# A change to a kernel

A Trainium2 kernel in Tile. Each change is traced through the code before it is run; then its result is given, and at the end why.

## The inputs

The reference program's inputs, by name, type and shape:

~~~text
L0_attn_x: float32 [32, 256, 128]
L0_attn_norm_gamma: float32 [128]
L0_attn_norm_beta: float32 [128]
L0_attn_in_w: float32 [128, 768]
L0_attn_in_b: float32 [768]
L0_attn_conv_w: float32 [256, 1, 3]
L0_attn_conv_b: float32 [256]
L0_attn_A_log: float32 [256, 64]
L0_attn_B_p: float32 [256, 64]
L0_attn_C_p: float32 [256, 64]
L0_attn_D_p: float32 [256]
L0_attn_out_w: float32 [256, 128]
L0_attn_out_b: float32 [128]
L0_ffn_gate_w: float32 [16, 128]
L0_ffn_Wg: float32 [16, 256, 128]
L0_ffn_Wu: float32 [16, 256, 128]
L0_ffn_Wd: float32 [16, 128, 256]
L0_ffn_Ws_g: float32 [256, 128]
L0_ffn_Ws_u: float32 [256, 128]
L0_ffn_Ws_d: float32 [128, 256]
L1_attn_qkv_w: float32 [128, 384]
L1_attn_qkv_b: float32 [384]
L1_attn_gate_w: float32 [128, 128]
L1_attn_gate_b: float32 [128]
L1_attn_ln_g: float32 [128]
L1_attn_ln_b: float32 [128]
L1_ffn_gate_w: float32 [128, 8]
L1_ffn_gate_b: float32 [8]
L1_ffn_w1: float32 [8, 128, 512]
L1_ffn_b1: float32 [8, 512]
L1_ffn_w2: float32 [8, 512, 128]
L1_ffn_b2: float32 [8, 128]
L1_ffn_ws1: float32 [128, 512]
L1_ffn_bs1: float32 [512]
L1_ffn_ws2: float32 [512, 128]
L1_ffn_bs2: float32 [128]
L2_attn_W_dq: float32 [128, 32]
L2_attn_W_uq: float32 [32, 128]
L2_attn_W_dkv: float32 [128, 32]
L2_attn_W_uk: float32 [32, 128]
L2_attn_W_uv: float32 [32, 128]
L2_attn_W_o: float32 [128, 128]
L2_ffn_base_W: float32 [128, 128]
L2_ffn_base_b: float32 [128]
L2_ffn_shared_A: float32 [16, 128]
L2_ffn_shared_B: float32 [128, 16]
L2_ffn_routed_A: float32 [6, 16, 128]
L2_ffn_routed_B: float32 [6, 128, 16]
L2_ffn_router_W: float32 [6, 128]
L2_ffn_router_b: float32 [6]
L3_attn_W_in: float32 [128, 128]
L3_attn_b_in: float32 [128]
L3_attn_W_out: float32 [128, 128]
L3_attn_b_out: float32 [128]
L3_attn_decay: float32 []
L3_attn_mix: float32 []
L3_ffn_in_proj_w: float32 [384, 128]
L3_ffn_in_proj_b: float32 [384]
L3_ffn_out_proj_w: float32 [128, 128]
L3_ffn_out_proj_b: float32 [128]
L3_ffn_ln1_g: float32 [128]
L3_ffn_ln1_b: float32 [128]
L3_ffn_ln2_g: float32 [128]
L3_ffn_ln2_b: float32 [128]
L3_ffn_w_group: float32 [128, 4]
L3_ffn_b_group: float32 [4]
L3_ffn_w_expert: float32 [4, 128, 2]
L3_ffn_b_expert: float32 [4, 2]
L3_ffn_w1: float32 [8, 128, 256]
L3_ffn_b1: float32 [8, 256]
L3_ffn_w2: float32 [8, 256, 128]
L3_ffn_b2: float32 [8, 128]
~~~

## The kernel

This version passes the check below. Parts that the changes do not touch are left out, as marked.

~~~python
import itertools
from contextlib import ExitStack
import numpy as np
import concourse.bass as bass
import concourse.tile as tile
from concourse import mybir
from concourse.masks import make_identity
F32 = mybir.dt.float32
BF16 = mybir.dt.bfloat16
F32R = mybir.dt.float32r
AF = mybir.ActivationFunctionType
ALU = mybir.AluOpType
# ... lines 13 to 16 left out
NB, SEQ, D = 32, 256, 128
NT = NB * SEQ // P
# ... lines 19 to 155 left out
        self.nc.vector.tensor_scalar(m, m, count - 0.5, None, ALU.is_lt)
        return m
    def to_channels(self, dst, pp, wk, stats, affine=None):
        nc = self.nc
        for blk in range(NBLK):
            xn = wk.tile([P, 4, D], F32, name="xn")
            for i in range(4):
                self.normed(xn[:, i, :], 4 * blk + i, *stats)
            t = pp.tile([P, 512], F32, name="t")
            self.transpose4(t, xn)
            if affine is None:
                nc.scalar.copy(dst[:, blk, :], t)
            else:
                nc.scalar.activation(
                    dst[:, blk, :], t, AF.Identity, bias=affine[1], scale=affine[0]
                )
class Norm:
    def __init__(self, K, pool, tag, double):
        self.nc, self.n = K.nc, 2 if double else 1
        self.st = pool.tile([P, NT, 6], F32, name=f"st_{tag}")
        self.mean, self.dif, self.m2 = (
            pool.tile([P, NT], F32, name=f"{n}_{tag}") for n in ("mean", "dif", "m2")
        )
        self.v, self.t, self.u, self.root = (
            pool.tile([P, self.n, NT], F32, name=f"{n}_{tag}") for n in ("v", "t", "u", "r")
        )
        self.r = self.root[:, 0, :]
        if double:
            self.r2 = self.root[:, 1, :]
    def take(self, src, lo, hi):
        for j in range(lo, hi):
            self.nc.vector.bn_stats(self.st[:, j, :], src[:, j, :])
    def close(self, lo, hi):
        for _ in self.steps(lo, hi):
            pass
    def steps(self, lo, hi):
        nc = self.nc
        st = self.st[:, lo:hi, :]
        mean, dif, m2 = (a[:, lo:hi] for a in (self.mean, self.dif, self.m2))
        v, t, u, r = (a[:, :, lo:hi] for a in (self.v, self.t, self.u, self.root))
        nc.vector.tensor_add(mean, st[:, :, 1], st[:, :, 4])
        yield
        nc.vector.tensor_scalar_mul(mean, mean, 0.5)
        yield
        nc.vector.tensor_sub(dif, st[:, :, 1], st[:, :, 4])
        yield
        nc.vector.tensor_mul(dif, dif, dif)
        yield
        nc.vector.tensor_add(m2, st[:, :, 2], st[:, :, 5])
        yield
        nc.vector.scalar_tensor_tensor(m2, dif, D / 4.0, m2, ALU.mult, ALU.add)
        yield
        nc.vector.tensor_scalar(v[:, 0], m2, 1.0 / D, LN_EPS, ALU.mult, ALU.add)
        yield
        if self.n == 2:
            nc.vector.tensor_scalar(
                v[:, 1], m2, (1.0 + LN_EPS) / D, LN_EPS**2, ALU.mult, ALU.add
            )
            yield
        ri, ti, vi = (a.bitcast(mybir.dt.int32) for a in (r, t, v))
        nc.vector.tensor_scalar(ti, vi, 1, None, ALU.logical_shift_right)
        yield
        nc.vector.tensor_scalar(ri, ti, -1.0, float(0x5F3759DF), ALU.mult, ALU.add)
        yield
        nc.vector.tensor_mul(t, r, r)
        yield
        nc.vector.tensor_mul(t, t, v)
        yield
        nc.vector.tensor_scalar(u, t, 0.375, -1.25, ALU.mult, ALU.add)
        yield
        nc.vector.tensor_mul(u, u, t)
        yield
        nc.vector.scalar_tensor_tensor(r, u, 1.875, r, ALU.add, ALU.mult)
        yield
        nc.vector.tensor_mul(t, r, r)
        yield
        nc.vector.tensor_mul(t, t, v)
        yield
        nc.vector.tensor_scalar(t, t, -0.5, 1.5, ALU.mult, ALU.add)
        yield
# ... lines 236 to 242 stand in the diff
        self.groups = ranks * NT * P // self.GROUP + self.NE
        self.count = self.NE * self.ROOM
        dram = K.pool(es, tag + "slots", 1, DRAM)
        self.rows = dram.tile([self.count, self.WIDE], F32, name=f"{tag}_rows")
        self.back = dram.tile([self.count + ranks * NT * P, D], F32, name=f"{tag}_back")
    def fill(self, pool):
        nc = self.K.nc
        n = 6
        blank = [pool.tile([P, n, self.WIDE], F32, name=f"blank{i}") for i in range(2)]
        for t in blank:
            nc.gpsimd.memset(t, 0.0)
        rows = self.rows.rearrange("(c p n) w -> c p n w", p=P, n=n)
        for i in range(self.count // P // n):
            t = blank[i % 2]
            nc.gpsimd.iota(
                t[:, :, D], pattern=[[1, n]], base=i * n * P, channel_multiplier=n,
                allow_small_or_imprecise_dtypes=True,
            )
            nc.gpsimd.dma_start(rows[i], t)
    def begin(self, pool, most):
        nc = self.K.nc
        self.every = pool.tile([P, P], BF16, name="every")
        self.first = pool.tile([P, P], BF16, name="first")
        nc.gpsimd.memset(self.every, 1.0)
        nc.gpsimd.affine_select(
            out=self.first, in_=self.every, pattern=[[1, P]], compare_op=ALU.is_gt, fill=0.0,
            base=0, channel_multiplier=-1,
        )
        self.go_on = pool.tile([P, self.NE, most], F32, name="go_on")
        nc.gpsimd.memset(self.go_on, 1.0)
        nc.gpsimd.memset(self.go_on[:, :, 0:1], 0.0)
        self.seen = pool.tile([P, self.NE], F32, name="seen")
        self.floor = pool.tile([P, self.NE], F32, name="floor")
        for t in (self.seen, self.floor):
            nc.gpsimd.iota(
                t, pattern=[[self.ROOM, self.NE]], base=0, channel_multiplier=0,
                allow_small_or_imprecise_dtypes=True,
            )
        n = NT * P // self.GROUP
        self.steps = pool.tile([P, n], F32, name="steps")
        nc.gpsimd.iota(
            self.steps, pattern=[[self.GROUP, n]], base=0, channel_multiplier=0,
            allow_small_or_imprecise_dtypes=True,
        )
        self.number = pool.tile([1, self.groups], F32, name="number")
        nc.gpsimd.iota(
            self.number, pattern=[[1, self.groups]], base=0, channel_multiplier=0,
            allow_small_or_imprecise_dtypes=True,
        )
    def belongs(self, row, j, n, rank):
        self.K.nc.gpsimd.iota(
            row[:, j : j + n, D], pattern=[[P, n]], base=self.count + (rank * NT + j) * P,
            channel_multiplier=1, allow_small_or_imprecise_dtypes=True,
        )
    def places(self, pool, bank, picks, out):
        NE = self.NE
        nc = self.K.nc
        n, most = picks[0].shape[1], self.go_on.shape[2]
        def new(name, dtype=F32):
            return pool.tile([P, NE * most], dtype, name=name)[:, 0 : NE * n]
        taken = new("taken", BF16).rearrange("p (e n) -> p e n", e=NE)
        turned = [m.rearrange("p n e -> p e n") for m in picks]
        if len(picks) == 1:
            nc.vector.tensor_copy(taken, turned[0])
        else:
            nc.vector.tensor_add(taken, *turned)
        yield
        yield "PE"
        t = bank()
        before, total = (
            (t[:, i, 0 : NE * n] if len(t.shape) == 3 else t[:, i * NE * n : (i + 1) * NE * n])
            .rearrange("p (e n) -> p e n", e=NE)
            for i in range(2)
        )
        nc.tensor.matmul(before, self.first, taken, start=True, stop=True)
        nc.tensor.matmul(total, self.every, taken, start=True, stop=True)
        sums = new("sums").rearrange("p (e n) -> p e n", e=NE)
        if n == most:
            nc.vector.tensor_tensor_scan(
                sums.rearrange("p e n -> p (e n)"), self.go_on.rearrange("p e n -> p (e n)"),
                total.rearrange("p e n -> p (e n)"), 0.0, ALU.mult, ALU.add,
            )
        else:
            for e in range(NE):
                nc.vector.tensor_tensor_scan(
                    sums[:, e, :], self.go_on[:, e, 0:n], total[:, e, :], 0.0, ALU.mult, ALU.add
                )
        slot = new("slot").rearrange("p (e n) -> p e n", e=NE)
        nc.vector.tensor_sub(slot, sums, total)
        nc.vector.tensor_add(slot, slot, before)
        yield
        nc.vector.tensor_add(slot, slot, self.seen.unsqueeze(2).to_broadcast([P, NE, n]))
        nc.vector.tensor_add(self.seen, self.seen, sums[:, :, n - 1])
        yield
        for m, u in zip(picks, out):
            mine = new("mine").rearrange("p (n e) -> p n e", e=NE)
            s = pool.tile([P, most], F32, name="place")[:, 0:n]
            nc.vector.tensor_mul(mine, m, slot.rearrange("p e n -> p n e"))
            yield
            nc.vector.tensor_reduce(s, mine, axis=AX.X, op=ALU.add)
            yield
            nc.vector.tensor_copy(u, s)
            yield
    def finish(self, pool, long, expert, start):
        NE, G, n = self.NE, self.GROUP, self.groups
        nc = self.K.nc
        most = NT * P // G
        count = pool.tile([P, NE], F32, name="count")
        nc.vector.tensor_sub(count, self.seen, self.floor)
        over = pool.tile([P, NE, most], F32, name="over")
        nc.vector.tensor_tensor(
            over, count.unsqueeze(2).to_broadcast([P, NE, most]),
            self.steps.unsqueeze(1).to_broadcast([P, NE, most]), ALU.is_gt,
        )
        need = pool.tile([P, NE], F32, name="need")
        nc.vector.tensor_reduce(need, over, axis=AX.X, op=ALU.add)
        end = pool.tile([P, NE], F32, name="end")
        nc.vector.tensor_tensor_scan(end, self.every[:, 0:NE], need, 0.0, ALU.mult, ALU.add)
        past = pool.tile([1, n, NE - 1], F32, name="past")
        nc.vector.tensor_tensor(
            past, self.number.unsqueeze(2).to_broadcast([1, n, NE - 1]),
            end[0:1, 0 : NE - 1].unsqueeze(1).to_broadcast([1, n, NE - 1]), ALU.is_ge,
        )
        which = pool.tile([1, n], F32, name="which")
        nc.vector.tensor_reduce(which, past, axis=AX.X, op=ALU.add)
        nc.vector.tensor_scalar(expert, which, float(long), None, ALU.mult)
        nc.vector.tensor_mul(
            past, past, need[0:1, 0 : NE - 1].unsqueeze(1).to_broadcast([1, n, NE - 1])
        )
        mine = pool.tile([1, n], F32, name="mine_of")
        nc.vector.tensor_reduce(mine, past, axis=AX.X, op=ALU.add)
        nc.vector.tensor_sub(mine, self.number, mine)
# ... lines 375 to 378 left out
        self.K.tc.declare_no_dep(ins, group=key, reason="rows that differ")
        self.K.tc.add_to_no_dep_group(key, ins)
    def send(self, slot, row):
        i = self.K.nc.gpsimd.indirect_dma_start(
            self.rows, bass.IndirectOffsetOnAxis(ap=slot, axis=0), row, None
        )
        self.free(self.tag + "send", i.ins)
    def result(self, place, row):
        i = self.K.nc.gpsimd.indirect_dma_start(
            self.back, bass.IndirectOffsetOnAxis(ap=place, axis=0), row, None
        )
        self.free(self.tag + "result", i.ins)
    def experts(self, w_all, expert, start, F, act):
        K, tag = self.K, self.tag
        nc = K.nc
        N, FC = self.GROUP // P, F // P
# ... lines 395 to 397 left out
        with ExitStack() as ps:
# ... lines 399 to 404 left out
            def fetch(g):
                at = nc.sync.value_load(
                    start[0:1, g : g + 1], min_val=0, max_val=self.count - self.GROUP
                )
                xs = gp.tile([P, N, self.WIDE], F32, name="xs")
                nc.sync.dma_start(
                    xs, self.rows[bass.ds(at, self.GROUP)].rearrange("(n p) w -> p n w", p=P)
# ... lines 412 to 472 left out
def l0_attn(K):
# ... lines 474 to 476 left out
    with ExitStack() as es:
# ... lines 478 to 512 left out
        for n in range(3):
            for row, t in ((0, 0), (2, SEQ - 1)):
                nc.gpsimd.affine_select(
                    out=valid, in_=valid, pattern=[[1, SEQ]], compare_op=ALU.not_equal, fill=0.0,
                    base=-(4 * n + row) * SEQ - t, channel_multiplier=SEQ,
# ... lines 518 to 605 left out
        py = K.pool(es, "a0py", 2, PSUM)
# ... lines 607 to 755 left out
    NE, CAP, F = 16, 32, 256
# ... lines 757 to 1001 left out
                        nc.scalar.activation(h[:, c, :], g, AF.Gelu)
                        nc.vector.tensor_mul(h[:, c, :], h[:, c, :], u)
                    if late:
                        lower(*late)
                    late = (e, hb, h)
                    if hb == 0 and e + 2 < NE:
                        experts.append(expert(e + 2))
            lower(*late)
        norm = K.next_norm()
        with ExitStack() as ps:
            bw = K.pool(ps, "f0b", 3)
            pt = K.pool(ps, "f0bt", 3, PSUM)
            po = K.pool(ps, "f0bo", 3, PSUM)
            def turn(b):
                t = pt.tile([P, 4, D], F32, name="t")
                put = bw.tile([P, 4, SEQ], F32, name="put")
                for g in range(4):
                    nc.tensor.transpose(
                        t[:, g, :], xs[:, g, b].rearrange("p a s -> p (a s)"), K.ident
                    )
                at, score = (tab[:, b // 8, k, b % 8, :] for k in range(2))
                nc.vector.tensor_tensor(
                    put, pos.unsqueeze(1).to_broadcast([P, 4, SEQ]),
                    at.unsqueeze(2).to_broadcast([P, 4, SEQ]), ALU.is_equal,
                )
                eo = bw.tile([P, 4, D], F32, name="eo")
                for g in range(4):
                    nc.scalar.activation(eo[:, g, :], t[:, g, :], AF.Copy, scale=score[:, g : g + 1])
                return put, eo
            def give(b, put, eo):
                o = po.tile([P, 2, D], F32, name="o")
                for h in range(2):
                    for g in range(4):
                        nc.tensor.matmul(
                            o[:, h, :], put[:, g, h * P : (h + 1) * P], eo[:, g, :],
                            start=g == 0, stop=g == 3,
                        )
                xb = K.x[:, 2 * b : 2 * b + 2, :]
                nc.vector.tensor_add(xb, xb, o)
            def sums(b):
                norm.take(K.x, 2 * b, 2 * b + 2)
                if b % 16 == 15:
                    norm.close(2 * b - 30, 2 * b + 2)
            late = []
            for b in range(NB + 2):
                if b < NB:
                    late.append((b, *turn(b)))
                if 0 < b <= NB:
                    give(*late.pop(0))
                if b > 1:
                    sums(b - 2)
def layer1(K):
    nc, ins = K.nc, K.ins
    NE, F = 8, 512
    FC, CHUNK = F // P, 16
    LONG = 2 * F + FC + D
    S = K.slots1
    before, after = K.norm_of_x, K.next_norm()
    def numbers(w, e, eng):
        eng.dma_start(w[:, 0:F], ins["f1_w1"][e])
        eng.dma_start(
            w[:, F : 2 * F].rearrange("p (c d) -> p c d", c=FC),
            ins["f1_w2"][e].rearrange("(c p) d -> p c d", p=P),
        )
        eng.dma_start(w[:, 2 * F : 2 * F + FC], ins["f1_b1"][:, e * FC : (e + 1) * FC])
    with ExitStack() as es:
        sp = K.pool(es, "l1", 1)
        xnT = sp.tile([P, NBLK, 512], F32, name="xnT")
        row = sp.tile([P, NT, S.WIDE], F32, name="row")
        weight = sp.tile([P, NT], F32, name="weight")
        nmr = sp.tile([P, NT], F32, name="nmr")
        expert = sp.tile([1, S.groups], mybir.dt.int32, name="expert")
        start = sp.tile([1, S.groups], mybir.dt.int32, name="start")
        b2 = sp.tile([3, NE + 1, D], BF16, name="b2")
        w = K.load(sp, "a1_w")
        wq, wkk, wv, wg = (w[:, i * D : (i + 1) * D] for i in range(4))
        cols = K.load(sp, "a1_cols")
        bq, bk, bg, gamma, beta = (cols[:, i : i + 1] for i in range(5))
        gate_w = K.load(sp, "f1_gate_w")
        gate_b = K.load_bcast(sp, "f1_gate_b", NE)
        shared = sp.tile([P, LONG], F32, name="shared")
        numbers(shared, NE, nc.sync)
        S.begin(sp, CHUNK)
        order = sp.tile([P, NE], F32, name="order")
        nc.gpsimd.iota(
            order, pattern=[[-1, NE]], base=NE, channel_multiplier=0,
            allow_small_or_imprecise_dtypes=True,
        )
        with ExitStack() as bs:
            bp = K.pool(bs, "l1b", 1)
            K.second_biases(bp, b2, "f1_b2")
            bv = sp.tile([3, D], BF16, name="bv")
            nc.vector.tensor_copy(
                bv, K.split(bp, K.load_rows(bp, "a1_bv"), K.parts(bp, 3), "bv")
            )
        three = S.every[0:3, :]
        tri = K.causal(sp)
        mask = sp.tile([P, 3, P], F32, name="mask")
        nc.gpsimd.memset(mask, 1.0)
        nc.gpsimd.tensor_copy(mask[:, 0, :], tri)
        nc.gpsimd.tensor_copy(mask[:, 2, :], tri)
        nbq = sp.tile([P, 1], F32, name="nbq")
        nc.vector.tensor_scalar_mul(nbq, bq, -1.0)
        rw = K.pool(es, "l1r", 1)
        lw = K.pool(es, "l1l", 2)
        active, ready, turned, logits, hold = [], [], [], {}, {}
        def settle(lo):
            hi = lo + CHUNK
            for _ in after.steps(lo, hi):
                yield
            nc.vector.scalar_tensor_tensor(
                nmr[:, lo:hi], after.mean[:, lo:hi], -1.0, after.r[:, lo:hi], ALU.mult, ALU.mult
            )
            yield
            for j in range(lo, hi):
                nc.scalar.activation(
                    row[:, j, 0:D], K.x[:, j, :], AF.Identity, bias=nmr[:, j : j + 1],
                    scale=after.r[:, j : j + 1],
                )
                if j % 4 == 3:
                    ready.append(j // 4)
                yield
        def gate(pt, pl):
            count = [g for g in active if hold.get(g[1])][:1]
            new = ready.pop(0) if ready else None
            old = turned.pop() if turned else None
            if new is not None:
                t = pt.tile([P, 512], F32, name="t")
                K.transpose4(t, row[:, 4 * new : 4 * new + 4, 0:D])
            if count or old is not None:
                u = pl.tile([P, 512], F32, name="u")
            if old is not None:
                out = u[:, 0 : 4 * NE].rearrange("p (n e) -> p n e", n=4)
                for i in range(4):
                    nc.tensor.matmul(
                        out[:, i, :], xnT[:, old, i * P : (i + 1) * P], gate_w, start=True,
                        stop=True,
                    )
            if new is not None:
                nc.scalar.copy(xnT[:, new, :], t)
                turned.append(new)
            if old is not None:
                lo, at = 4 * old // CHUNK * CHUNK, 4 * old % CHUNK
                if at == 0:
                    logits[lo] = lw.tile([P, CHUNK, NE], F32, name="lg")
                nc.vector.tensor_add(
                    logits[lo][:, at : at + 4, :], out,
                    gate_b.unsqueeze(1).to_broadcast([P, 4, NE]),
                )
                if at == CHUNK - 4:
                    active.append((choose(lo), lo))
            for g in count:
                hold[g[1]] = u[:, 256:512]
                go(g)
        def choose(lo):
            n, hi = CHUNK, lo + CHUNK
            lg = logits.pop(lo)
            def new(name, *shape):
                return rw.tile([P, n, *shape], F32, name=name)
            def wide(t):
                return t.unsqueeze(2).to_broadcast([P, n, NE])
            eq, best = new("eq", NE), new("best")
            tops, picks = [], []
            for i in range(2):
                m, pick = new(f"m{i}"), new(f"pick{i}", NE)
                nc.vector.tensor_reduce(m, lg, axis=AX.X, op=ALU.max)
# ... lines 1168 to 1186 left out
            yield from S.places(rw, lambda: hold.pop(lo), picks, slots)
# ... lines 1188 to 1190 left out
            w0 = row[:, lo:hi, D + 1]
# ... lines 1192 to 1195 left out
            for i in range(2):
                S.belongs(row, lo, n, i)
                if i == 1:
                    nc.gpsimd.tensor_copy(w0, weight[:, lo:hi])
                for j in range(lo, hi):
                    S.send(slots[i][:, j - lo : j - lo + 1], row[:, j, :])
# ... lines 1202 to 1323 left out
        with ExitStack() as ps:
# ... lines 1325 to 1354 left out
            ):
# ... lines 1356 to 1363 left out
                S.finish(rw, LONG, expert, start)
        qs.close()
        S.experts(w_all, expert, start, F, AF.Gelu)
HEADS, HD = 16, 8
# ... lines 1368 to 1373 left out
def attention(K, es, tag, rows, wq, wk, wv, qb, kb, wo, bias, dst, causal, more=None):
# ... lines 1375 to 1465 left out
        for i, (bias, to) in enumerate(((qb, qs[b % RING]), (kb, keys[b % RING]))):
# ... lines 1467 to 1526 left out
    def lower(b):
# ... lines 1528 to 1533 left out
        row = wp.tile([2 * HEADS, SEQ], F32R, name="row")
        nc.vector.tensor_copy(row, t.rearrange("n h q -> n (h q)"))
        for i in range(2):
            for j in range(2):
                r = i * HEADS + j * PAIRS
                at = 64 * j + TOP + i
                nc.sync.dma_start(
                    qs[b % RING][at : at + 1].bitcast(F32), row[r : r + PAIRS].bitcast(F32)
# ... lines 1542 to 1618 left out
        before = b - 1 if 1 <= b <= NB else None
# ... lines 1620 to 1645 left out
    with K.tc.manual_schedule(engines={nc.tensor.engine, nc.scalar.engine, nc.vector.engine}):
# ... lines 1647 to 1676 left out
        norm, after = K.norms
# ... lines 1678 to 1722 left out
    NE, R, CHUNK = 6, 16, 16
# ... lines 1724 to 1924 left out
        with K.tc.manual_schedule(engines={nc.tensor.engine, nc.scalar.engine, nc.vector.engine}):
# ... lines 1926 to 1933 left out
def l3_ffn(K):
    nc, ins = K.nc, K.ins
    NG, NE, F = 4, 8, 256
    FC, CHUNK = F // P, 8
    S = K.slots3
    LONG = 2 * F + FC + D
    with ExitStack() as es:
        sp = K.pool(es, "f3", 1)
        row = sp.tile([P, NT, S.WIDE], F32, name="y")
        y = row[:, :, 0:D]
        b2 = sp.tile([3, NE, D], BF16, name="b2")
        expert = sp.tile([1, S.groups], mybir.dt.int32, name="expert")
        start = sp.tile([1, S.groups], mybir.dt.int32, name="start")
        S.begin(sp, CHUNK)
        ln = K.load_bcast(sp, "f3_ln", 4 * D).rearrange("p (n d) -> p n d", n=4)
        after, first = K.norms
# ... lines 1950 to 1952 left out
        with ExitStack() as ps:
# ... lines 1954 to 2050 left out
            def choose(lo):
# ... lines 2052 to 2065 left out
                nc.vector.tensor_reduce(m, e, axis=AX.X, op=ALU.max)
                yield
                nc.vector.tensor_tensor(
                    best, e, m.unsqueeze(2).to_broadcast([P, n, NG]), ALU.is_equal
                )
                yield
                nc.vector.tensor_mul(best, best, order.unsqueeze(1).to_broadcast([P, n, NG]))
                yield
                nc.vector.tensor_reduce(m, best, axis=AX.X, op=ALU.max)
                yield
                nc.vector.tensor_tensor(
                    best, best, m.unsqueeze(2).to_broadcast([P, n, NG]), ALU.is_equal
                )
                yield
                both = new("both", 2, NG)
                nc.vector.tensor_mul(
                    both, le.rearrange("p n (g e) -> p n e g", e=2),
                    best.unsqueeze(2).to_broadcast([P, n, 2, NG]),
                )
                yield
                two = new("two", 2)
                nc.vector.tensor_reduce(two, both, axis=AX.X, op=ALU.add)
                yield
                high, low = new("high"), new("low")
                nc.vector.tensor_tensor(high, two[:, :, 0], two[:, :, 1], ALU.max)
                nc.vector.tensor_tensor(low, two[:, :, 0], two[:, :, 1], ALU.min)
                yield
                nc.vector.tensor_sub(low, low, high)
                nc.scalar.activation(low, low, AF.Exp)
                later = new("later")
                nc.vector.tensor_tensor(later, two[:, :, 1], two[:, :, 0], ALU.is_gt)
                yield
                pick = new("pick", NG, 2)
                nc.vector.tensor_mul(
                    pick[:, :, :, 1], best, later.unsqueeze(2).to_broadcast([P, n, NG])
                )
                nc.vector.scalar_tensor_tensor(low, low, 1.0, sum_g, ALU.add, ALU.mult)
                yield
                nc.vector.tensor_sub(pick[:, :, :, 0], best, pick[:, :, :, 1])
                nc.vector.reciprocal(row[:, lo:hi, D + 1], low)
                yield
                slot = lw.tile([P, n], mybir.dt.uint32, name="slot")
                yield from S.places(
                    rw, lambda: hold.pop(lo), [pick.rearrange("p n g e -> p n (g e)")], [slot]
                )
                for j in range(lo, hi):
                    S.send(slot[:, j - lo : j - lo + 1], row[:, j, :])
                    yield
            def go(g):
                before = [a for a in active if a[1] is not None][:1]
                if hold.get(g[1]) is True or (g[1] is not None and g not in before):
                    return
                word = next(g[0], g)
                if word is g:
                    active.remove(g)
                elif word == "PE":
                    hold[g[1]] = True
            def more(t, bank):
                if t is None:
                    while active or pairs or turned:
                        gate(bank)
                        for g in list(active):
                            go(g)
                    return
                b, p = t // PAIRS - 1, t % PAIRS
                for _ in range(2):
                    next(entering, None)
                if p == 7 and 0 <= b < NB:
                    after.take(y, 2 * b, 2 * b + 2)
                    two = K.x[:, 2 * b : 2 * b + 2, :]
                    nc.gpsimd.tensor_add(two, two, spread(2, 3))
                    if (2 * b + 2) % CHUNK == 0:
                        active.append((settle(2 * b + 2 - CHUNK), None))
                if p == 1 or t >= NB * PAIRS:
                    gate(bank)
                for g in list(active):
                    go(g)
            run = attention(
                K, ps, "f3", rows, wq, wk, wv, qb, kb, wo, bias, y, False, more
            )
            next(run)
            yield row.rearrange("p n w -> p (n w)"), itertools.islice(run, 3 * RING)
            S.belongs(row, 0, NT, 0)
            lw = K.pool(ps, "f3lw", 2)
            rw = K.pool(ps, "f3rw", 1)
            for _ in run:
                pass
        with ExitStack() as ps:
            w_all = K.pool(ps, "f3wa", 1).tile([P, NE, LONG], F32, name="w_all")
            for e in range(NE):
                nc.sync.dma_start(w_all[:, e, 0:F], ins["f3_w1"][e])
                nc.sync.dma_start(
                    w_all[:, e, F : 2 * F].rearrange("p (c d) -> p c d", c=FC),
                    ins["f3_w2"][e].rearrange("(c p) d -> p c d", p=P),
                )
            nc.sync.dma_start(
                w_all[:, :, 2 * F : 2 * F + FC], ins["f3_b1"].rearrange("p (e c) -> p e c", c=FC)
            )
            nc.scalar.copy(w_all[0:3, :, 2 * F + FC :], b2)
            S.finish(K.pool(ps, "f3n", 1), LONG, expert, start)
            S.experts(w_all, expert, start, F, AF.Relu)
        dst = K.out.rearrange("(j p) d -> p j d", p=P)
        with ExitStack() as ps:
            ps.enter_context(K.tc.manual_schedule(engines={nc.scalar.engine, nc.vector.engine}))
            bp = K.pool(ps, "f3b", 4)
            last = first
            def join(i):
                t = S.results(bp, 0, i)
                nc.vector.tensor_add(y[:, i : i + 8, :], y[:, i : i + 8, :], t)
                last.take(y, i, i + 8)
            def close(lo, hi):
                last.close(lo, hi)
                nc.vector.scalar_tensor_tensor(
                    nmr[:, lo:hi], last.mean[:, lo:hi], -1.0, last.r[:, lo:hi], ALU.mult, ALU.mult
                )
                for j in range(lo, hi):
                    nc.scalar.activation(
                        y[:, j, :], y[:, j, :], AF.Identity, bias=nmr[:, j : j + 1],
                        scale=last.r[:, j : j + 1],
                    )
            def end(i):
                s = slice(i, i + 4)
                nc.vector.tensor_mul(y[:, s, :], y[:, s, :], spread(4, 2))
                nc.gpsimd.tensor_add(K.x[:, s, :], K.x[:, s, :], y[:, s, :])
                nc.sync.dma_start(dst[:, s, :], K.x[:, s, :])
            for q in range(5):
                if q < 4:
                    for i in (16 * q, 16 * q + 8):
                        join(i)
                    close(16 * q, 16 * q + 16)
                if q:
                    for i in range(16 * q - 16, 16 * q, 4):
                        end(i)
def build(tc, ins, out):
    with ExitStack() as es:
        K = Ctx(tc, ins, es)
        K.out = out
        K.slots1 = Slots(K, es, "f1", 2)
        K.slots3 = Slots(K, es, "f3", 1)
        for stage in (l0_attn, l0_ffn, layer1, l2_attn):
            stage(K)
        last = l3_ffn(K)
        middle(K, *next(last))
        for _ in last:
            pass
def layout(i):
    def col(*vs):
        return np.ascontiguousarray(
            np.concatenate([np.asarray(v).reshape(-1, P).T for v in vs], axis=1)
        )
    def row(v):
        return np.asarray(v).reshape(1, -1)
    L = {"x": np.asarray(i["L0_attn_x"]).reshape(NB * SEQ, D)}
    a = {k[8:]: np.asarray(v) for k, v in i.items() if k.startswith("L0_attn_")}
    L["a0_in_w"] = a["in_w"]
    L["a0_in_bu"] = row(a["in_b"][:256])
    L["a0_cols"] = col(a["norm_gamma"], a["norm_beta"], a["in_b"][256:])
    L["a0_D"] = a["D_p"].reshape(-1, 4).T
    L["a0_conv_w"] = a["conv_w"][:, 0, :].T
    L["a0_conv_b"] = row(a["conv_b"])
    for n, v in (("A", a["A_log"]), ("B", a["B_p"]), ("C", a["C_p"])):
        L["a0_" + n] = v.reshape(2, P, -1).transpose(0, 2, 1).reshape(P, P)
    L["a0_out_w"], L["a0_out_b"] = a["out_w"], row(a["out_b"])
    a = {k[7:]: np.asarray(v) for k, v in i.items() if k.startswith("L0_ffn_")}
    L["f0_gate_w"] = a["gate_w"].T
    L["f0_wsg"], L["f0_wsu"], L["f0_wsd"] = a["Ws_g"].T, a["Ws_u"].T, a["Ws_d"].T
# ... lines 2232 to 2236 left out
    L["a1_bv"] = row(a["qkv_b"][256:])
    a = {k[7:]: np.asarray(v) for k, v in i.items() if k.startswith("L1_ffn_")}
    L["f1_gate_w"], L["f1_gate_b"] = a["gate_w"], row(a["gate_b"])
# ... lines 2240 to 2242 left out
    L["f1_b2"] = np.concatenate([a["b2"], row(a["bs2"])])
# ... lines 2244 to 2254 left out
    L["f2_up"] = np.concatenate(
        [a["shared_B"].T, a["routed_B"].transpose(0, 2, 1).reshape(-1, D), row(a["base_b"])]
    )
    L["f2_router_w"], L["f2_router_b"] = a["router_W"].T, row(a["router_b"])
    a = {k[8:]: np.asarray(v) for k, v in i.items() if k.startswith("L3_attn_")}
    L["a3_w_in"], L["a3_w_out"] = a["W_in"].T, a["W_out"].T
    L["a3_b_in"], L["a3_b_out"] = col(a["b_in"]), row(a["b_out"])
    L["a3_dm"] = row(np.stack([a["decay"], a["mix"]]))
    a = {k[7:]: np.asarray(v) for k, v in i.items() if k.startswith("L3_ffn_")}
    w, b = a["in_proj_w"].T, row(a["in_proj_b"])
# ... lines 2265 to 2268 left out
    L["f3_wo"], L["f3_bo"] = a["out_proj_w"].T, row(a["out_proj_b"])
    L["f3_ln"] = row(np.stack([a["ln1_g"], a["ln1_b"], a["ln2_g"], a["ln2_b"]]))
# ... lines 2271 to 2273 left out
    L["f3_gate_b"] = row(np.concatenate([a["b_group"], a["b_expert"].reshape(-1)]))
# ... lines 2275 to 2291 left out
~~~

## The check

Each version is built for the chip and then run in the instruction-level simulator with its race detector on. The run must end, and the outputs must be finite and agree with the reference within bounds. A version can fail by a data race, a semaphore race, a deadlock, NaN or inf, wrong values, a read of memory that it has not written, or a refusal by the build. The simulator fills memory that was never written with NaN and refuses most reads of bytes that still belong to an earlier tile. Tile gives a tile its slot at its first write; tiles of one tag take their slots in the order in which the code first writes them, while other ready work may be reordered; a deadlock over slots is found when the kernel is built.

## Change 1, to the kernel above

~~~diff
--- before.py
+++ after.py
@@ -236,7 +236,7 @@
         nc.vector.tensor_mul(r, r, t)
         yield
 class Slots:
-    GROUP, WIDE, NE = 256, D + 2, 8
+    GROUP, WIDE, NE = 256, D + 16, 8
     ROOM = NT * P + GROUP
     def __init__(self, K, es, tag, ranks):
         self.K, self.tag, self.ranks = K, tag, ranks
~~~

### Trace

1. The diff has one hunk: `WIDE` goes from `D + 2` (130) to `D + 16` (144). Through it change the DRAM tile `{tag}_rows`, the two `blank` tiles, `row` in `layer1` and in `l3_ffn` (`[P, NT, S.WIDE]`), the `xs` tile in `fetch`, and the flat view that `l3_ffn` yields. `GROUP`, `NE` and `ROOM` stay.

2. Constants. NT = 32·256/128 = 64, ROOM = 64·128 + 256 = 8448, and count = 8·8448 = 67584. In `fill`, 67584/128/6 = 88 trips exactly, so the view `"(c p n) w -> c p n w"` divides whatever w is. A `rows[i]` block and its `blank` tile are both [128, 6, 144].

3. Does `fill` leave new columns unwritten? `nc.gpsimd.memset(t, 0.0)` covers the whole tile, 144 columns of each n, and the iota then sets column 128. Trips 0, 44 and 87 each send 144 written columns. The DRAM slots therefore start with zeros in columns 129..143; this place closes by the memset.

4. Shapes of the indirect DMAs. `send` moves `row[:, j, :]`, now [128, 144], into `self.rows`, whose rows have 144 elements, 576 bytes. Source and destination widths agree, and the slot index counts rows on axis 0. `back` is [.., D] and unchanged. `fetch` reads `bass.ds(at, 256)` as "(n p) w -> p n w" into `xs` [P, 2, 144], which matches too.

5. Who writes each column of `row` in `layer1`? For chunk lo = 0, hi = 16: `settle` writes `row[:, j, 0:D]`, columns 0..127. `S.belongs(row, lo, n, i)` writes `row[:, j : j + n, D]`, column 128. `nc.gpsimd.tensor_copy(w0, weight[:, lo:hi])` writes `row[:, lo:hi, D + 1]`, column 129. For the middle chunk lo = 32 and the last chunk lo = 48 the same three writers apply.

6. Is there a writer for columns 130..143? The tile is made by `sp.tile([P, NT, S.WIDE], F32, name="row")` with no memset printed. `K.transpose4` only reads `row[:, ..., 0:D]`. Lines 1188 to 1190 and 1192 to 1195 are left out; the printed lines around them concern the slots and `w0`. On the unchanged width of 130, columns 0..129 were the entire row, so the three writers covered it exactly; nothing needed to touch anything beyond.

7. Who reads them? `S.send(slots[i][:, j - lo : j - lo + 1], row[:, j, :])` takes the whole last dimension. With j = 0 that is 144 elements per partition, of which 14 (56 bytes) have had no write since `row` got its slot. Those bytes hold either NaN fill or data of a tile from `l0_attn` or `l0_ffn`, as `row` comes from a pool opened after those stages. Tile's dependencies cannot help, because no write exists to wait for.

8. Could the contents be harmless? The values would go to columns 130..143 of a slot, and expert work that uses only 0..129 would ignore them; lines 412 to 472 are not shown. Harmless use does not remove the read itself, which the check refuses.

9. The `l3_ffn` row. `y = row[:, :, 0:D]`, `S.belongs(row, 0, NT, 0)` writes column D, and `nc.vector.reciprocal(row[:, lo:hi, D + 1], low)` writes D + 1. The `send` again takes `row[:, j, :]`. The tile is first yielded flat, now 9216 elements per partition instead of 8320, to `middle`, whose body is left out; it may write some of those bytes. The `layer1` case comes earlier in any event.

10. Space. Each `row` grows by 64·14·4 = 3584 bytes per partition, to 36864; `blank` grows by 336 bytes for each tile and `xs` by 112 for each buffer. The total cannot be formed, as many tiles sit in left-out lines. The Trainium skill's SBUF page puts the usable space near 208 KiB per partition. A refusal for space is thus possible but not shown.

11. Ordering. No instruction, semaphore or pool tag is added. The sends remain in their no-dependency group and target distinct rows; with 576-byte rows they still do not overlap, so no race arises from width.

12. Weighing. The first certain fault on every schedule is the first `send` in `layer1`, which reads 14 columns per partition with no printed writer. A build refusal for 3584 extra bytes would come earlier but rests on an unseen total; NaN reported on the way is the nearer alternative name for the same bytes. The forecast is a read of memory not written or still another tile's.

Verdict before the run: it reads memory that it has not written, or goes out of bounds (chance of passing: 6 in 100).

### Result

The version read memory that it had not written, or went out of bounds.

~~~text
RuntimeError: Attempt to read data for sbuf tensor row_6018 (id: 611) accessed memory that's potentially conflicting with
  - xs_3404 (line 801, 
~~~

## Trying a fix

Steps 6 and 7 found this fault. The message's `row_6018` is likely the `layer1` tile; `xs_3404`, line 801, belongs to `l0_ffn`, and the text is cut after it. Both `row` tiles need columns 130 to 143 written before `send`, including step 9's tile in `l3_ffn`.

~~~diff
--- before.py
+++ after.py
@@ -1103,4 +1103,5 @@
         nbq = sp.tile([P, 1], F32, name="nbq")
         nc.vector.tensor_scalar_mul(nbq, bq, -1.0)
+        nc.gpsimd.memset(row[:, :, D + 2 :], 0.0)
         rw = K.pool(es, "l1r", 1)
         lw = K.pool(es, "l1l", 2)
@@ -2146,4 +2147,5 @@
             next(run)
             yield row.rearrange("p n w -> p (n w)"), itertools.islice(run, 3 * RING)
+            nc.gpsimd.memset(row[:, :, D + 2 :], 0.0)
             S.belongs(row, 0, NT, 0)
             lw = K.pool(ps, "f3lw", 2)
~~~

Each memset writes the 14 added columns of all 64 rows before any `send`, so all 144 sent elements are written, and Tile makes the first write wait for the earlier tiles. In `l3_ffn` it follows `middle`, which uses the bytes first. No space is added. The risks are the earlier first write of `row` in `layer1`, which could disturb slot order, and left-out consumers of the wider `xs`; both seem small. Chance of passing: 85 in 100.

The patched version passed the check.

The pass confirms that the two memsets together remove the refused read, and that the earlier first write of `row` in `layer1` caused no deadlock; the patched version was not run on a chip. It cures the fault and keeps the full width, at the cost of two added Pool writes. Neither hunk was tested alone. Whether `middle` uses the added bytes of the `l3_ffn` tile, as the try says, and whether that tile needed its own memset, rests on the body of `middle`, which is left out. Whether the zeros change any result that a chip would give rests on the left-out lines of `experts`: if nothing there uses the added columns, the memsets change only what those columns hold.

## Why change 1 failed

A tile that is filled column by column but sent whole needs a writer for each of its columns before the send. The check sets this rule: it refuses most reads of bytes that still belong to an earlier tile. At a width of 130 the writers of columns 0 to 129 covered the row exactly, which protected `S.send` before the change.

On a chip the leftovers would be copied into DRAM columns 130 to 143. Whether anything uses them there lies in the left-out lines of `experts`, so harm is unclear and not run.

The trace in hindsight. The forecast was right, and steps 5 to 7, which hold, decided it. Recounted: 67584/128/6 = 88, 64·144 = 9216, 64·130 = 8320, growth 3584 bytes. For the read that was refused, the message settles step 7's alternative between NaN fill and an earlier tile's data in favour of the latter. It also settles step 10's doubt, as the build did not refuse for space. Steps 6, 8 and 9 leaned on left-out lines. The second place, in `l3_ffn` (step 9), was not reached by the failing run; the patched version fills the added columns there too.

To carry over. When a constant widens a row that is written column by column but sent whole, list the writers of every new column in each tile that uses the constant, before the first whole-row read.
